# A change to a kernel

A Trainium2 kernel in raw Bass. Each change is traced through the code before it is run; then its result is given, and at the end why.

## The inputs

From the reference program:

~~~python
kernel_name = 'mk_seq_preln_d2_jaxref_r8_e4fa82'
~~~

The reference program's inputs, by name, type and shape:

~~~text
L0_attn_x: float32 [2, 1024, 256]
L0_attn_norm_w: float32 [256]
L0_attn_norm_b: float32 [256]
L0_attn_x_proj_w: float32 [256, 256]
L0_attn_dt_proj_w: float32 [256, 128]
L0_attn_dt_proj_b: float32 [256]
L0_attn_A_log: float32 [256, 64]
L0_attn_D_param: float32 [256]
L0_attn_out_proj_w: float32 [256, 256]
L0_ffn_Wg: float32 [256, 8]
L0_ffn_w1: float32 [8, 256, 1024]
L0_ffn_w2: float32 [8, 1024, 256]
L1_attn_Wq: float32 [256, 256]
L1_attn_bq: float32 [256]
L1_attn_Wk: float32 [256, 256]
L1_attn_bk: float32 [256]
L1_attn_Wv: float32 [256, 256]
L1_attn_bv: float32 [256]
L1_attn_Wo: float32 [256, 256]
L1_attn_bo: float32 [256]
L1_ffn_w_gate: float32 [1024, 256]
L1_ffn_w_up: float32 [1024, 256]
L1_ffn_w_down: float32 [256, 1024]
~~~

## The kernel

This version passes the check below. Parts that the changes do not touch are left out, as marked.

~~~python
from contextlib import ExitStack
from math import gcd
import numpy as np
import concourse.bass as bass
from concourse import mybir
P = 128
F32 = mybir.dt.float32
BF16 = mybir.dt.bfloat16
U32 = mybir.dt.uint32
ALU = mybir.AluOpType
ACT = mybir.ActivationFunctionType
AX = mybir.AxisListType
BATCH, SEQ, D = 2, 1024, 256
TOK = BATCH * SEQ
TILES = TOK // P
DH = D // P
RANK, STATE, CSPAN = 128, 64, 64
EXPERTS, FF = 8, 1024
CAP = -(-5 * TOK * 2 // (4 * EXPERTS))
SLOTS = EXPERTS * CAP
# ... lines 21 to 26 stand in the diff
        self.q, self.met = q, {}
    def wait_ge(self, sem, value):
        if value > self.met.get(id(sem), 0):
            self.q.wait_ge(sem, value)
            self.met[id(sem)] = value
class Tally:
    def __init__(self, sem):
        self.sem, self.n = sem, 0
    def up(self, by=1):
        self.n += by
        return by
class Kit:
    def __init__(self, nc, ctx):
        self.nc, self.ctx, self.named = nc, ctx, {}
        self.pe, self.act, self.dve = Queue(nc.tensor), Queue(nc.scalar), Queue(nc.vector)
        self.pool, self.sp = Queue(nc.gpsimd), Queue(nc.sync)
# ... lines 43 to 46 left out
        self.dve_own = Tally(self.sem("dve_own"))
        self.act_own = Tally(self.sem("act_own"))
    def sem(self, name):
        if name not in self.named:
            self.named[name] = self.ctx.enter_context(self.nc.semaphore("s_" + name))
        return self.named[name]
    def sb(self, name, shape, dt=F32, ctx=None):
        return (ctx or self.ctx).enter_context(self.nc.sbuf_tensor(name, shape, dt))
    def dram(self, name, shape, dt=F32):
        return self.nc.dram_tensor(name, shape, dt).ap()
class BankTable:
    def __init__(self, k, banks, keys):
        self.of, count = {}, k.products
        for u, key in enumerate(keys):
# ... lines 61 to 66 left out
    def bank(self, key):
        return self.banks[self.of[key][0]]
# ... lines 69 to 71 left out
    def is_evac(self, key):
        b, n = self.of[key]
        return self.evac[b], n + 1
# ... lines 75 to 79 left out
    def evacs(self, key):
        return self.evac[self.of[key][0]], 1
T = 64
CHUNKS = TOK // T
CPB = SEQ // T
G = 16
GROUPS = P // G
ROWG = 4
RCH = P // ROWG
LAG = 2
S = 8
# ... lines 91 to 95 left out
def build(nc, a, out):
    with ExitStack() as ctx:
        k = Kit(nc, ctx)
        sem = k.sem
        s = dict(parts_d=k.dram("parts_d", [NP, DH, P, TOK], BF16),
# ... lines 101 to 108 stand in the diff
        s |= dict(zip(("norm_w", "norm_b", "skip_w", "dt_b", "bq"), (cols[:, i, :] for i in range(5))))
        s["cols"] = cols
        k.pool.q.memset(s["eps"][:, :], EPS)
        k.pool.q.memset(s["one"][:, :], 1.0).then_inc(sem("ones"), 1)
# ... lines 113 to 119 stand in the diff
            selective_scan(k, a, s)
            nc.all_engine_barrier()
        rest(k, a, out, s)
PREPARE = (("moments", (0,)), ("scale", 0), ("turn", 0), ("moments", (1, 2, 3)), ("project", 0), ("scale", 1), ("softplus", 0),
           ("sum", 0), ("turn", 1), ("split", 0), ("project", 1), ("scale", 2), ("softplus", 1),
# ... lines 125 to 127 left out
    for step, blk in PREPARE:
# ... lines 129 to 137 left out
def load_rows(k, s, c):
# ... lines 139 to 142 left out
    for at in range(S):
        k.sp.q.dma_start(s["xdiag"][NP * DH * at:NP * DH * (at + 1), buf, :, at // 2].rearrange("r b d e -> r b (d e)"),
                         x_src[at]).then_inc(ld, 16)
    for dh in range(DH):
        k.sp.q.dma_start(s["bstat"][dh:ROWS:DH, buf, :, STATE * dh:STATE * (dh + 1)], b_src).then_inc(ld, 16)
    for g in range(ROWG):
        src = s["parts_d"][:, :, RCH * g:RCH * (g + 1), t].rearrange("k h p t -> (k h) p t")
        k.sp.q.dma_start(s["rows"][32 * g:32 * g + NP * DH, buf, :, :], src).then_inc(ld, 16)
# ... lines 151 to 155 left out
def prepare(k, a, s):
    pe, act, dve, pool, sp, sem = k.pe, k.act, k.dve, k.pool, k.sp, k.sem
    ident = s["ident"]
    with ExitStack() as ctx:
        sb = lambda name, shape, dt=F32: k.sb(name, shape, dt, ctx)
# ... lines 161 to 166 left out
        for n in range(2):
            dt_parts.append(sb(f"dt_parts{n}", [P, 3, DH, 512], BF16))
            x_parts.append(sb(f"x_parts{n}", [P, 3, 8 * D + 2], BF16))
            if n == 0:
# ... lines 171 to 176 left out
                mom = sb("mom", [P, TILES, 2])
                var = sb("var", [P, TILES])
        b_parts = sb("b_parts", [P, 4, 4, 3, STATE], BF16)
        x1 = sb("x1n", [P, TILES // 2, D])
# ... lines 181 to 185 left out
        rstd = sb("rstd", [P, 2, TILES])
        x_in = a["x"].rearrange("b (i p) d -> p (b i) d", p=P)
        table = BankTable(k, 8, prepare_products())
        tiles_of = lambda blk: range(4 * blk, 4 * blk + 4)
# ... lines 190 to 197 left out
        def on_sp():
# ... lines 199 to 203 left out
            for step, blk in PREPARE:
# ... lines 205 to 208 left out
                elif step == "split":
                    st = sem(f"parts_st{blk % 2}")
# ... lines 211 to 234 left out
        def on_pool():
            for n in range(2):
                ins = pool.q.memset(x_parts[n][:, :, :].bitcast(F32), 0.0)
            ins.then_inc(sem("words_zero"), 1)
            pool.q.memset(s["bstat"][:, :, :, :].bitcast(F32), 0.0)
            pool.q.memset(s["rows"][:, :, :, :].bitcast(F32), 0.0).then_inc(sem("diag_zero"), 1)
            pool.q.memset(s["zero"][:, :], 0.0)
            pool.q.memset(s["cstat"][:, :, :], 0.0).then_inc(sem("zeroed"), 1)
            pool.q.memset(s["xdiag"][:, 1].bitcast(F32), 0.0).then_inc(sem("xdiag_zero1"), 1)
            pool.wait_ge(sem("a_lo"), 1)
            for j in range(3):
                pool.q.dma_start(s["decay_parts_d"][j].rearrange("h p n -> p h n"), a_parts[:, j, :, :]
                                 ).then_inc(sem("a_parts_st"), 16)
            pool.wait_ge(sem("xh"), 1)
            pool.q.memset(s["astat"][:, :, :].bitcast(F32), 0.0).then_inc(sem("astat_zero"), 1)
            pool.wait_ge(sem("a_parts_st"), 48)
            pool.wait_ge(sem("astat_zero"), 1)
            for g in range(ROWG):
                for dh in range(DH):
                    for j, (first, n) in enumerate(((0, 3), (6, 2), (10, 1))):
                        row = 32 * g + first + dh
                        pool.q.dma_start(
                            s["astat"][row:row + 2 * n - 1:2, RCH * g:RCH * (g + 1), dh * STATE:(dh + 1) * STATE],
                            s["decay_parts_d"][j:j + 1, dh, RCH * g:RCH * (g + 1), :].broadcast_to([n, RCH, STATE])
                        ).then_inc(sem("astat_ld"), 16)
            for blk in range(4):
                x_dst = s["x_parts_d"][t5_of(blk)].rearrange("(u p i) m d e -> u p i m (d e)", u=2, i=2)
                for j, made in enumerate(("hi", "mid", "lo")):
                    for u in range(2):
                        if blk == 3 and j == 2:
                            continue
                        pool.wait_ge(sem("x_" + made), 2 * blk + u + 1)
                        for m, (moving, _) in enumerate(INPUT_PAIRS):
                            if moving == j:
                                pool.q.dma_start(x_dst[u, :, :, m, :], x_words(blk, u, j)
                                                 ).then_inc(sem(f"x_st{blk % 2}"), 16)
        def on_act():
            own = k.act_own
# ... lines 273 to 288 left out
                act.q.activation(sd[:, 0, t], mom[:, t, 1], ACT.Sqrt, bias=s["eps"][:, 0:1]).then_inc(sem("p_sd"), 1)
                act.wait_ge(sem("p_var"), n + 1)
                act.q.activation(sd[:, 1, t], var[:, t], ACT.Sqrt, bias=s["eps"][:, 0:1]).then_inc(sem("p_sd"), 1)
            def turn(blk):
                if blk >= 2:
                    act.wait_ge(sem("dtx"), blk - 1)
                for dh in range(DH):
                    key = ("xn", blk, dh)
                    act.wait_ge(*table.is_full(key))
                    act.q.activation(xn_t[:, blk % 2, dh, :], table.bank(key)[:, :], ACT.Identity, bias=s["norm_b"][:, dh:dh + 1],
                                     scale=s["norm_w"][:, dh:dh + 1]).then_inc(*table.evacs(key))
# ... lines 300 to 357 left out
        def on_dve():
            own = k.dve_own
# ... lines 360 to 392 left out
            def scale(blk):
# ... lines 394 to 396 left out
                for once, made in ((True, "x1n"), (False, "xh")):
                    for i in tiles_of(blk):
                        dst = x1[:, i % (TILES // 2), :] if once else xa[:, i, :]
# ... lines 400 to 540 left out
NR = 4
HS = 5
ZEROS = 4
CT = P // T
# ... lines 545 to 565 left out
def scan_schedule():
# ... lines 567 to 599 left out
    for gi in range(TOTAL + GROUPS + LAG + len(TILE_END)):
# ... lines 601 to 614 left out
        c_read, step = divmod(gi - LAG, GROUPS)
# ... lines 616 to 618 left out
        for at, what in TILE_END:
            ended, rest = divmod(gi - LAG - GROUPS - len(Y_STEPS) - at, GROUPS * CT)
            if rest == GROUPS * (CT - 1) and 0 <= ended < TILES:
                yield from finish(ended, what)
        if j == 0 and 1 <= c < CHUNKS - 1:
            yield ("load_parts", c + 1)
        if gi == GROUPS + 2:
# ... lines 626 to 632 stand in the diff
    while routing:
# ... lines 634 to 644 stand in the diff
        tri_f, tri = sb("r_tri_f", [P, 2, P]), sb("r_tri", [P, 2, P], BF16)
        decay = sb("decay", [P, NB, G, T])
# ... lines 647 to 651 left out
        y_sb = sb("y_sb", [P, 2, P])
        y_t = sb("y_t", [P, DH, P])
# ... lines 654 to 659 stand in the diff
        top_i = sb("r_top_i", e3, U32)
        top_f = sb("r_top_f", [P, NR, 2])
        red_ = sb("r_red", [P, 3, NR])
        ones = sb("r_ones", [P, NR])
        before = sb("r_before", [P, EXPERTS])
        rows, xdiag, bstat, x_flat = s["rows"], s["xdiag"], s["bstat"], a["x"].rearrange("b s d -> (b s) d")
# ... lines 666 to 671 left out
        n_carried = lambda gi: gi + 1 - GROUPS * (gi // (GROUPS * CPB) + 1)
        half_slot = lambda c, half: (2 * c + half) % HS
        first_d = lambda j, half: 64 * (j // 4) + 32 * half + 8 * (j % 4)
# ... lines 675 to 681 stand in the diff
            def load_epilogue(i):
# ... lines 683 to 690 left out
            for kind, *x in schedule:
                if kind == "load_parts":
                    c = x[0]
                    sp.wait_ge(sem("inputs"), GROUPS * (c - 1))
# ... lines 695 to 700 left out
                elif kind == "resid":
                    c = x[0]
                    sp.wait_ge(sem("z_free"), x1_at[c])
                    sp.q.dma_start(s["x1_d"][c * P:(c + 1) * P, :], x1o[:, c % NR, :]).then_inc(sem(f"x1_st{c % NR}"), 16)
                elif kind == "load_epilogue":
                    load_epilogue(x[0])
                elif kind == "load_weights":
# ... lines 708 to 719 stand in the diff
                        for w, name in zip(expert_weights(s["shared"]), ("w1", "w2")):
                            sp.q.dma_start(w[:, e], a[name][e]).then_inc(sem(f"w_expert{e}"), 16)
            for i in range(NR):
                sp.wait_ge(sem(f"x1_st{i}"), 16 * (TILES // NR))
        def on_pe():
# ... lines 725 to 736 left out
            def stream(gi):
# ... lines 738 to 746 left out
                for half in range(2):
                    d = slice(first_d(j, half), first_d(j, half) + 8)
                    for b in range(BLKS):
                        to = per_d(bank_in[gi % 2])[:, 8 * half:8 * half + 8, S * b:S * (b + 1)]
# ... lines 751 to 753 left out
            def y(c, js):
                if js[0] == 0:
                    pe.wait_ge(sem("scan"), GROUPS * (c + 1))
# ... lines 757 to 780 left out
            for kind, *x in schedule:
# ... lines 782 to 803 left out
                elif kind == "tr":
# ... lines 805 to 811 stand in the diff
                    ins.then_inc(sem("r_xT"), 1)
# ... lines 813 to 830 left out
        def on_act():
# ... lines 832 to 857 left out
            sds, exps, tiles, firsts = Tally(sem("r_mom")), Tally(sem("r_sub")), Tally(sem("r_xT")), Tally(sem("first"))
            for kind, *x in schedule:
# ... lines 860 to 875 left out
                elif kind == "y_out":
# ... lines 877 to 880 left out
                    for th in range(CT):
                        for half in range(2):
                            at = half_slot(CT * i + th, half) > half_slot(CT * i + th, 1 - half)
# ... lines 884 to 910 left out
        def on_dve():
            own = k.dve_own
# ... lines 913 to 917 left out
            def scan(gi):
# ... lines 919 to 934 left out
                dve.q.tensor_tensor_scan(
                    out=h[:, half_slot(c, half), ch:ch + G, :].rearrange("p d t -> p (d t)"),
                    data0=decay[:, gi % NB, :, :].rearrange("p d t -> p (d t)"), data1=bank_in[gi % 2],
                    initial=0.0, op0=ALU.mult, op1=ALU.add).then_inc(sem("scan"), 1)
            def done(ins):
                ins.then_inc(own.sem, own.up())
# ... lines 941 to 943 left out
            for kind, *x in schedule:
# ... lines 945 to 950 left out
                if kind == "resid":
# ... lines 952 to 954 left out
                    if c >= NR:
                        dve.wait_ge(sem(f"x1_st{c % NR}"), 16 * (c // NR))
# ... lines 957 to 964 left out
                blk, args = x[0], x[1:]
                first, n = ROUTED[blk]
                at, n3, b3 = first % NR, n * EXPERTS, [P, n, EXPERTS]
                logit, prob, place, kept, tmp, cum, cs, top = (
                    v[:, 0:n, :] for v in (logit_, prob_, place_, kept_, tmp_, cum_, cs_, top_))
                hots = (oh0_[:, 0:n, :], oh1_[:, 0:n, :])
                red, ind, tiles = red_[:, :, 0:n], ind_[:, 0:n, :], slice(first, first + n)
# ... lines 972 to 983 left out
                elif kind == "rstd":
                    sds.up()
                    dve.wait_ge(sds.sem, sds.n)
                    done(dve.q.reciprocal(rstd[:, 0:n], sd[:, 0:n]))
                elif kind == "norm":
                    settle()
                    dve.wait_ge(sem("r_mom"), blk + 1)
# ... lines 991 to 999 stand in the diff
                    dve.wait_ge(logits.sem, logits.n)
                    dve.q.tensor_copy(logit[:, args[0], :], bank_z[:, 256:256 + EXPERTS]).then_inc(sem("z_free"), 1)
                    z_logit = args[1] + 1
# ... lines 1003 to 1020 left out
                elif kind == "top":
# ... lines 1022 to 1024 left out
                    done(ins)
                elif kind == "index":
                    settle()
                    for i in range(n):
                        ins = dve.q.max_index(top_i[:, i, :], top[:, i, :], prob[:, i, :])
# ... lines 1030 to 1035 stand in the diff
                    for j in range(2):
                        ins = dve.q.tensor_tensor(hots[j], per_expert(erow[:, 0, :]), per_tile(top_f[:, 0:n, j]), ALU.is_equal)
                    done(ins)
                elif kind == "ind":
                    settle()
                    dve.q.tensor_tensor(ind[:, :, :], hots[0], hots[1], ALU.add).then_inc(sem("r_ind"), 1)
                elif kind == "place":
# ... lines 1043 to 1045 left out
                    dve.q.tensor_copy(flat(place), bank_z[:, 256:256 + n3]).then_inc(sem("z_free"), 1)
# ... lines 1047 to 1066 left out
                elif kind in ("pick", "keep"):
                    settle()
                    done(dve.q.tensor_tensor(tmp[:, :, :], hots[args[0]], place[:, :, :] if kind == "pick" else kept[:, :, :],
                                             ALU.mult))
                elif kind in ("where", "keeps"):
                    settle()
# ... lines 1073 to 1079 stand in the diff
                    settle()
                    dve.q.tensor_scalar(slots[:, args[0], tiles], red[:, 2, :], float(SLOTS), None, ALU.add
                                        ).then_inc(sem("r_slot"), 1)
        def on_pool():
            wait_prepared(k, pool)
            pool.q.memset(ones[:, :], 1.0)
            pool.q.memset(before[:, :], 0.0)
            for kind, *x in schedule:
# ... lines 1088 to 1094 stand in the diff
                    pool.wait_ge(sem("exp"), 2 * gi + 2)
                    if c % CPB:
                        n, whole = n_carried(gi), carry[:, gi % NB, :]
                        half, ch = divmod(G * j, P // 2)
                        pool.wait_ge(sem("scan"), gi - GROUPS + 1)
                        if n > NB:
                            pool.wait_ge(sem("handed_on"), n - NB)
                        pool.q.tensor_tensor(whole, first, h[:, half_slot(c - 1, half), ch:ch + G, T - 1], ALU.mult
                                             ).then_inc(sem("carry_made"), 1)
                        pool.wait_ge(sem("z_free"), u0_at[c])
                        pool.wait_ge(sem("carry_made"), 2 * n - 1)
                        d = 64 * half + 8 * (j % 4)
                        own = u0[:, c % 2, d:d + 64].rearrange("p (h i) -> p h i", h=2)[:, :, 0:8]
                        pool.q.tensor_tensor(whole.rearrange("p (h i) -> p h i", h=2), whole.rearrange("p (h i) -> p h i", h=2), own,
                                             ALU.add).then_inc(sem("carry_made"), 1)
                        pool.wait_ge(sem("carry_made"), 2 * n)
                    pool.q.memset(first, 0.0).then_inc(sem("carried"), 1)
# ... lines 1112 to 1118 stand in the diff
                        in_=xl[:, first % NR + i, :], in_offset=None, bounds_check=SLOTS - 1, oob_is_err=False
                    ).then_inc(sem("scattered"), 16)
            pool.wait_ge(sem("scattered"), 32 * TILES)
        on_sp()
        on_act()
        on_pe()
        on_dve()
        on_pool()
def expert_weights(shared):
    half = P * P // 4
# ... lines 1129 to 1138 stand in the diff
    half_cap = CAP // 2
    ident = s["ident"]
    t_keys = lambda e: [("t", e, dh, first, n) for dh in range(DH) for first, n in ((0, 4), (4, 1))]
    u_keys = lambda e: [("u", e, f, c) for f in range(FT) for c in range(2)]
    d_keys = lambda e: [("d", e, st) for st in range(ST)]
# ... lines 1144 to 1146 left out
    table = BankTable(k, 8, order)
    on_act = {key for u, key in enumerate(order) if u % 2 == 0}
# ... lines 1149 to 1153 left out
    def on_pe():
        def transposes(e):
            pe.wait_ge(sem(f"xd_ld{e % 2}"), 16 * (e // 2 + 1))
# ... lines 1157 to 1163 left out
        def up(e):
            weights_here(pe, e, "w1")
            for key in t_keys(e):
                pe.wait_ge(*table.is_evac(key))
            for key in u_keys(e):
                _, _, f, c = key
                pe.wait_ge(*table.is_free(key))
                for dh in range(DH):
                    ins = pe.q.matmul(table.bank(key)[:, 0:half_cap], w1[:, e % 2, dh, f * P:(f + 1) * P],
                                      xdt[:, e % 2, dh, c * half_cap:(c + 1) * half_cap], start=dh == 0, stop=dh == 1)
                ins.then_inc(*table.fulls(key))
        def down(e):
            weights_here(pe, e, "w2")
            for key in u_keys(e):
                pe.wait_ge(*table.is_evac(key))
            for key in d_keys(e):
                st = key[2]
# ... lines 1181 to 1200 left out
    def wait_room(q, key):
# ... lines 1202 to 1205 left out
            q.wait_ge(*table.is_full(("u", e - 2, FT - 1, 1)))
# ... lines 1207 to 1213 stand in the diff
                dst, n = place(key)
                wait_room(act, key)
# ... lines 1216 to 1237 stand in the diff
            if e >= 2:
                sp.wait_ge(*table.is_full(u_keys(e - 2)[-1]))
                sp.q.dma_start(w1[:, e % 2, :, :], a["w1"][e]).then_inc(sem(f"w1_ld{e % 2}"), 16)
                sp.wait_ge(*table.is_full(d_keys(e - 2)[-1]))
                sp.q.dma_start(w2[:, e % 2, :, :], a["w2"][e]).then_inc(sem(f"w2_ld{e % 2}"), 16)
# ... lines 1243 to 1261 stand in the diff
        x1 = sb("x1", [P, TILES, D])
        wts = dict(wq=sb("wq", [P, DH, D]), wkv=sb("wkv", [P, DH, 2 * D]), wo=sb("wo", [P, DH, D]),
                   brow=sb("brow", [P, 3, D]),
                   c_decay_row=sb("dec_row", [P, SEQ]), c_decay_col=sb("dec_col", [P, TILES // BATCH]),
                   c_mask=sb("mask", [P, P]),
                   w_gu=sb("wgu", [P, 2, DH, FF]), w_down=sb("wd", [P, FT, D]))
        def later():
            k.sp.q.dma_start(x1[:, :, :], s["x1_d"].rearrange("(i p) d -> p i d", p=P)).then_inc(k.sem("x1_ld"), 16)
            for name, tile in wts.items():
                k.sp.q.dma_start(tile[tuple(slice(None) for _ in tile.shape)], a[name]).then_inc(k.sem("w_rest"), 16)
# ... lines 1272 to 1274 left out
        with ExitStack() as ctx:
            second_layer(k, s, ctx, x1, wts, out)
# ... lines 1277 to 1283 stand in the diff
          ("attend", 2), ("attend", 3), ("gate_up", 0), ("norm", ("m", 1)), ("ao", 2), ("ao", 3)]
for _blk in range(BLOCKS):
    SECOND += ([("gate_up", _blk)] if _blk else [])
    SECOND += ([("tr", ("m", _blk + 1))] if _blk + 1 < BLOCKS else [])
    SECOND += ([("norm", ("m", _blk + 2))] if _blk + 2 < BLOCKS else [])
    SECOND += [("down", _blk)]
def second_products():
    for step, x in SECOND:
# ... lines 1292 to 1298 left out
        elif step == "ao":
            yield from (("ao", i) for i in range(NT * x, NT * x + NT))
        elif step == "gate_up":
            yield from (("g", x, f, j) for f in range(FT) for j in range(2))
        elif step == "down":
            yield from (("d", i) for i in range(NT * x, NT * x + NT))
# ... lines 1305 to 1311 stand in the diff
    xl = sb("xl", [P, 2, NT, D])
    xt = sb("xt", [P, 2, DH, 512])
    qt = sb("qt", [P, 2, TOK])
# ... lines 1315 to 1319 left out
    at = sb("at", [P, 2, 2, 512])
# ... lines 1321 to 1323 left out
    stats, mom = sb("l2_stats", [P, 2, TILES, 6]), sb("l2_mom", [P, 2, TILES, 2])
    sd, rstd = sb("l2_sd", [P, 2, TILES]), sb("l2_rstd", [P, 2, TILES])
    warm = sb("warm", [P, 1])
    out_v = out.rearrange("b (i p) d -> p (b i) d", p=P)
    table = BankTable(k, 6, second_products())
    bank_kv = k.banks[6:8]
    tiles_of = lambda blk: range(NT * blk, NT * (blk + 1))
# ... lines 1331 to 1350 stand in the diff
    def on_dve():
        own = k.dve_own
        dve.wait_ge(sem("w_rest"), all_weights)
# ... lines 1354 to 1366 stand in the diff
            for i in tiles:
                if w:
                    dve.wait_ge(*table.is_evac(("ao", i)))
                else:
                    dve.wait_ge(sem("x2"), i + 1)
                ins = dve.q.bn_stats(stats[:, w, i, :], xb[:, i, :])
            ins.then_inc(own.sem, own.up())
            dve.wait_ge(own.sem, own.n)
# ... lines 1375 to 1379 left out
            dve.q.reciprocal(rstd[:, w, t], sd[:, w, t]).then_inc(own.sem, own.up())
            dve.wait_ge(own.sem, own.n)
# ... lines 1382 to 1387 left out
        def qkv(blk):
            pos = 512 * blk % SEQ
            t5 = slice(512 * blk, 512 * (blk + 1))
            for hh in range(2):
                dve.wait_ge(*table.is_evac(("q", blk, hh)))
                dve.q.tensor_tensor(qt[:, hh, t5], qt[:, hh, t5], dec_row[:, pos:pos + 512], ALU.mult
                                    ).then_inc(sem("q_decayed"), 1)
            for i in tiles_of(blk):
# ... lines 1396 to 1400 left out
                dve.q.tensor_tensor(kv[:, w, 0, :], bank[:, 0:D], brow[:, 0, :], ALU.add).then_inc(own.sem, own.up())
                k_biased = own.n
                dve.q.tensor_tensor(va[:, w, :, 0:P], bank[:, D:2 * D].rearrange("p (h e) -> p h e", h=2),
                                    brow[:, 1, :].rearrange("p (h e) -> p h e", h=2), ALU.add
                                    ).then_inc(*table.evacs(key))
                dve.wait_ge(own.sem, k_biased)
                dve.q.tensor_scalar(kv[:, w, 1, :], kv[:, w, 0, :], 0.0, dec_col[:, i % PER_SEQ:i % PER_SEQ + 1],
                                    ALU.max, ALU.mult).then_inc(sem("kv_ready"), 1)
# ... lines 1409 to 1416 left out
        def attend(blk):
            for hh in range(2):
                kd, kn = ("den", blk, hh), ("num", blk, hh)
                dve.wait_ge(*table.is_full(kd))
                dve.q.tensor_scalar(den[:, hh, :], table.bank(kd)[:, :], 1e-6, None, ALU.add).then_inc(*table.evacs(kd))
                dve.wait_ge(*table.is_evac(kd))
                dve.q.reciprocal(den[:, hh, :], den[:, hh, :]).then_inc(own.sem, own.up())
                dve.wait_ge(own.sem, own.n)
                dve.wait_ge(*table.is_full(kn))
                if blk >= 2:
                    dve.wait_ge(*table.is_full(("ao", NT * (blk - 2) + NT - 1)))
                dve.q.tensor_tensor(at[:, blk % 2, hh, :], table.bank(kn)[:, :], den[:, hh, :], ALU.mult
                                    ).then_inc(*table.evacs(kn))
        def attention_out(blk):
            for i in tiles_of(blk):
# ... lines 1432 to 1434 left out
                dve.q.tensor_tensor(xb[:, i, :], table.bank(key)[:, 0:D], x1[:, i, :], ALU.add
                                    ).then_inc(*table.evacs(key))
        def gate_up(blk):
            for f in range(FT):
                key = ("g", blk, f, 1)
                dve.wait_ge(*table.is_evac(("g", blk, f, 0)))
                dve.wait_ge(*table.is_full(key))
                if blk >= 2:
                    dve.wait_ge(*table.is_full(("d", NT * (blk - 2) + NT - 1)))
                dve.q.tensor_tensor(gt[:, blk % 2, f, :], table.bank(key)[:, :], sil[:, f % 2, :], ALU.mult
                                    ).then_inc(*table.evacs(key))
        def down(blk):
            for n, i in enumerate(tiles_of(blk)):
# ... lines 1448 to 1451 left out
                dve.q.tensor_tensor(o[:, blk % 2, n, :], table.bank(key)[:, 0:D], xb[:, i, :], ALU.add
                                    ).then_inc(*table.evacs(key))
        for step, x in SECOND:
# ... lines 1455 to 1468 left out
                gate_up(x)
# ... lines 1470 to 1475 stand in the diff
            w, blk, no = int(key[0] == "m"), key[1], norm_no[key]
            t = slice(NT * blk, NT * (blk + 1))
            act.wait_ge(sem("l2_mom"), no + 1)
            act.q.activation(sd[:, w, t], mom[:, w, t, 1], ACT.Sqrt, bias=eps[:, 0:1]).then_inc(sem("l2_sd"), 1)
        def transposes(key):
            no = norm_no[key]
            for dh in range(DH):
                kt = ("t", key, dh)
                act.wait_ge(*table.is_full(kt))
                if no >= 2:
                    kind, blk = key_no[no - 2]
                    act.wait_ge(*table.is_full(("kv", NT * blk + NT - 1) if kind == "a" else ("g", blk, FT - 1, 1)))
                act.q.copy(xt[:, no % 2, dh, :], table.bank(kt)[:, :]).then_inc(*table.evacs(kt))
        for step, x in SECOND:
# ... lines 1490 to 1495 left out
            elif step == "qkv":
                for hh in range(2):
                    key = ("q", x, hh)
                    act.wait_ge(*table.is_full(key))
                    act.q.activation(qt[:, hh, 512 * x:512 * (x + 1)], table.bank(key)[:, :], ACT.Relu,
                                     bias=s["bq"][:, hh:hh + 1]).then_inc(*table.evacs(key))
            elif step == "gate_up":
                for f in range(FT):
                    key = ("g", x, f, 0)
                    act.wait_ge(*table.is_full(key))
                    if f >= 2 or x:
                        act.wait_ge(*table.is_evac(("g", x, f - 2, 1) if f >= 2 else ("g", x - 1, f + FT - 2, 1)))
                    act.q.activation(sil[:, f % 2, :], table.bank(key)[:, :], ACT.Silu).then_inc(*table.evacs(key))
    def on_pe():
# ... lines 1510 to 1520 left out
        def qkv(blk):
            u = norm_no["a", blk] % 2
            for dh in range(DH):
                pe.wait_ge(*table.is_evac(("t", ("a", blk), dh)))
# ... lines 1525 to 1558 left out
        def attention_out(blk):
            for hh in range(2):
                pe.wait_ge(*table.is_evac(("num", blk, hh)))
# ... lines 1562 to 1568 left out
        def gate_up(blk):
            u = norm_no["m", blk] % 2
            for dh in range(DH):
                pe.wait_ge(*table.is_evac(("t", ("m", blk), dh)))
# ... lines 1573 to 1580 left out
        def down(blk):
            for f in range(FT):
                pe.wait_ge(*table.is_evac(("g", blk, f, 1)))
# ... lines 1584 to 1590 left out
        for step, x in SECOND:
# ... lines 1592 to 1599 left out
            elif step == "gate_up":
                gate_up(x)
# ... lines 1602 to 1607 stand in the diff
                sp.wait_ge(*table.is_evac(("d", i - 1)))
                sp.wait_ge(*table.is_evac(("d", i)))
                sp.q.dma_start(out_v[:, i - 1:i + 1, :], o[:, blk % 2, n - 1:n + 1, :]
                               ).then_inc(sem(f"out_st{blk % 2}"), 16)
        for b in range(2):
            sp.wait_ge(sem(f"out_st{b}"), 32 * (BLOCKS // 2))
# ... lines 1614 to 1618 left out
def lay_out(v):
    f = np.ascontiguousarray
    halves_t = lambda w: w.T.reshape(DH, P, w.shape[0]).transpose(1, 0, 2)
    col = lambda w: w.reshape(DH, P).T
# ... lines 1623 to 1636 left out
    decay = np.exp(-pos / np.float32(SEQ)).astype(np.float32)
    head = np.arange(P) // DK
    bk, bv, bo = (v["L1_attn_" + n] for n in ("bk", "bv", "bo"))
    z |= {
# ... lines 1641 to 1646 stand in the diff
        "w_gate8": v["L0_ffn_Wg"].reshape(DH, P, EXPERTS).transpose(1, 0, 2),
        "w1": v["L0_ffn_w1"].reshape(EXPERTS, DH, P, FF).transpose(0, 2, 1, 3),
        "w2": v["L0_ffn_w2"].reshape(EXPERTS, FT, P, D).transpose(0, 2, 1, 3),
# ... lines 1650 to 1668 left out
~~~

## The check

Each version is built for the chip and then run in the instruction-level simulator with its race detector on. The run must end, and the outputs must be finite and agree with the reference within bounds. A version can fail by a data race, a semaphore race, a deadlock, NaN or inf, wrong values, a read of memory that it has not written, or a refusal by the build. The simulator fills memory that was never written with NaN and refuses most reads of bytes that still belong to an earlier tile. The race detector takes semaphore waits and drains, with what follows from them, as order. Queue order serves between TensorE's matmuls and transposes, except in the row-tile case below; on another engine it does not order a compute instruction's write after an earlier compute instruction's read, whatever the distance. It also counts as data races, when nothing orders them, two engines on one PSUM bank and 32-partition quadrant, reads included; two matmuls from different row tiles of one tiling mode into one bank and quadrant; and two Pool instructions in which different Q7 cores both read or both write the same 16 partitions, the cores being counted from each operand's start partition. A wait on an engine's compute instruction covers its earlier compute instructions. Most reads of SBUF or PSUM bytes last written under another tensor's name are refused, padding included.

## Change 1, to the kernel above

~~~diff
--- before.py
+++ after.py
@@ -21,6 +21,8 @@
 ST = CAP // P
 FT = FF // P
 HEADS, DK = 16, 16
+TOKEN, TOP, GATE = D, D + 1, D + 2
+DX = D + 4
 EPS = 1e-5
 class Queue:
     def __init__(self, q):
@@ -101,8 +103,8 @@
                  x_parts_d=k.dram("x_parts_d", [TOK, NP, D, 2], BF16), b_parts_d=k.dram("b_parts_d", [TOK, NP, STATE], BF16),
                  decay_parts_d=k.dram("decay_parts_d", [3, DH, P, STATE], BF16),
                  skip_d=k.dram("skip_d", [P, DH, TOK]), x1_d=k.dram("x1_d", [TOK, D]),
-                 disp_d=k.dram("disp_d", [SLOTS + 1, D]), eout_d=k.dram("eout_d", [SLOTS + 1, D]),
-                 ident=k.sb("ident", [P, P]), eps=k.sb("eps", [P, 1]), gates=k.sb("gates", [P, 2, TILES]),
+                 disp_d=k.dram("disp_d", [SLOTS, DX]), picked_d=k.dram("picked_d", [2 * TOK, D]),
+                 ident=k.sb("ident", [P, P]), eps=k.sb("eps", [P, 1]),
                  slots=k.sb("slots", [P, 2, TILES], U32), shared=k.sb("shared", [P, P * P // 2]),
                  one=k.sb("one", [P, 1]))
         cols = k.sb("cols", [P, 5, DH])
@@ -113,7 +115,7 @@
         with ExitStack() as scan_ctx:
             sb = lambda name, shape, dt=F32: k.sb(name, shape, dt, scan_ctx)
             s |= dict(cmat=sb("cmat", [P, BATCH, CSPAN]), cstat=sb("cstat", [P, CSPAN, 32]),
-                      rows=sb("rows", [P, 2, RCH, T], BF16), zero=sb("zero", [P, D]),
+                      rows=sb("rows", [P, 2, RCH, T], BF16), zero=sb("zero", [P, DX]),
                       xdiag=sb("xdiag", [P, 2, BLKS, S // 2, P, 2], BF16), bstat=sb("bstat", [P, 2, BLKS, P], BF16),
                       astat=s["shared"][:, :].bitcast(BF16).rearrange("p (c m) -> p c m", m=P))
             prepare(k, a, s)
@@ -626,7 +628,7 @@
             yield from (("load_epilogue", 0), ("load_weights",))
         if gi == 2 * GROUPS + 2:
             yield ("load_epilogue", 1)
-        if j == GROUPS // 2 and 4 <= c < 4 + ZEROS:
+        if j == GROUPS // 2 and 4 <= c < 4 + 2 * ZEROS:
             yield ("zero_slots", c - 4)
         if gi == TOTAL - 1:
             yield ("load_experts",)
@@ -634,11 +636,11 @@
         yield from advance()
 def selective_scan(k, a, s):
     pe, act, dve, pool, sp, sem = k.pe, k.act, k.dve, k.pool, k.sp, k.sem
-    ident, eps, gates, slots = s["ident"], s["eps"], s["gates"], s["slots"]
+    ident, eps, slots = s["ident"], s["eps"], s["slots"]
     with ExitStack() as ctx:
         sb = lambda name, shape, dt=F32: k.sb(name, shape, dt, ctx)
         h = sb("h", [P, HS, P // 2, T])
-        x1o, xl = sb("x1o", [P, NR, D]), sb("r_xl", [P, NR, D])
+        x1o, xl = sb("x1o", [P, NR, D]), sb("r_xl", [P, NR, DX])
         logit_, prob_, oh0_, oh1_, place_, kept_, tmp_, cum_, cs_, top_ = (
             sb("r_" + n, [P, NR, EXPERTS]) for n in ("logit", "prob", "oh0", "oh1", "place", "kept", "tmp", "cum", "cs", "top"))
         xt = sb("r_xt", [P, DH, P])
@@ -654,6 +656,7 @@
         e3 = [P, NR, EXPERTS]
         wg = sb("r_wg", [P, DH, EXPERTS])
         erow = sb("r_erow", [P, 2, EXPERTS])
+        token = sb("r_token", [P, 1, TILES])
         stats, mom = sb("r_stats", [P, NR, 6]), sb("r_mom", [P, NR, 2])
         sd, rstd = sb("r_sd", [P, NR]), sb("r_rstd", [P, NR])
         ind_ = sb("r_ind", e3, BF16)
@@ -675,7 +678,8 @@
         weights = ((w_out, "w_out", "w_out"),
                    (wg, "w_gate8", "route_w"),
                    (tri_f, "c_tri", "route_w"),
-                   (erow, "c_erow", "route_w"))
+                   (erow, "c_erow", "route_w"),
+                   (token, "c_token", "route_w"))
         per_d = lambda bank: bank.rearrange("p (d t) -> p d t", t=T)
         flat = lambda t: t.rearrange("p i e -> p (i e)")
         def on_sp():
@@ -708,12 +712,17 @@
                     for tile, name, done in weights:
                         sp.q.dma_start(tile[:, :, :], a[name]).then_inc(sem(done), 16)
                 elif kind == "zero_slots":
-                    n, rows = x[0], SLOTS // ZEROS
                     sp.wait_ge(sem("zeroed"), 1)
-                    sp.q.dma_start(s["disp_d"][rows * n:rows * (n + 1), :].rearrange("(p r) d -> p r d", p=P),
-                                   s["zero"][:, :].unsqueeze(1).broadcast_to([P, rows // P, D])).then_inc(sem("zeros"), 16)
-                    if n == 0:
-                        sp.q.dma_start(s["eout_d"][SLOTS:SLOTS + 1, :], s["zero"][0:1, :]).then_inc(sem("zeros"), 16)
+                    if x[0] < ZEROS:
+                        n, rows = x[0], SLOTS // ZEROS
+                        sp.q.dma_start(s["disp_d"][rows * n:rows * (n + 1), :].rearrange("(p r) d -> p r d", p=P),
+                                       s["zero"][:, :].unsqueeze(1).broadcast_to([P, rows // P, DX])
+                                       ).then_inc(sem("zeros"), 16)
+                    else:
+                        n, rows = x[0] - ZEROS, 2 * TOK // ZEROS
+                        sp.q.dma_start(s["picked_d"][rows * n:rows * (n + 1), :].rearrange("(p r) d -> p r d", p=P),
+                                       s["zero"][:, 0:D].unsqueeze(1).broadcast_to([P, rows // P, D])
+                                       ).then_inc(sem("picked_zeros"), 16)
                 elif kind == "load_experts":
                     sp.wait_ge(sem("inputs"), TOTAL)
                     for e in range(2):
@@ -805,7 +814,7 @@
                     blk, i, z = x
                     at = ROUTED[blk][0] % NR
                     pe.wait_ge(normed.sem, blk + 1)
-                    pe.wait_ge(sem("route_w"), 48)
+                    pe.wait_ge(sem("route_w"), 64)
                     pe.wait_ge(sem("z_free"), z)
                     for dh in range(DH):
                         ins = pe.q.transpose(bank_z[:, dh * P:(dh + 1) * P], xl[:, at + i, dh * P:(dh + 1) * P], ident[:, :])
@@ -991,9 +1000,11 @@
                     if blk and at == 0:
                         dve.wait_ge(sem("scattered"), 32 * first)
                     for i in range(n):
-                        ins = dve.q.tensor_scalar(xl[:, at + i, :], x1o[:, at + i, :], mom[:, i, 0:1], rstd[:, i:i + 1],
+                        ins = dve.q.tensor_scalar(xl[:, at + i, 0:D], x1o[:, at + i, :], mom[:, i, 0:1], rstd[:, i:i + 1],
                                                   ALU.subtract, ALU.mult)
                     ins.then_inc(sem("r_normed"), 1)
+                    dve.wait_ge(sem("route_w"), 64)
+                    dve.q.tensor_copy(xl[:, at:at + n, TOKEN], token[:, 0, tiles])
                     n_normed += 1
                 elif kind == "logit":
                     logits.up()
@@ -1030,6 +1041,7 @@
                     done(ins)
                 elif kind == "float":
                     settle()
+                    dve.q.tensor_copy(xl[:, at:at + n, TOP], top_i[:, 0:n, 0])
                     done(dve.q.tensor_copy(top_f[:, 0:n, :], top_i[:, 0:n, 0:2]))
                 elif kind == "hot":
                     settle()
@@ -1073,7 +1085,7 @@
                     done(dve.q.tensor_reduce(red[:, int(kind == "keeps"), :], tmp[:, :, :], AX.X, ALU.add))
                 elif kind == "gate":
                     settle()
-                    dve.q.tensor_tensor(gates[:, args[0], tiles], top[:, :, args[0]], red[:, 1, :], ALU.mult)
+                    dve.q.tensor_tensor(xl[:, at:at + n, GATE + args[0]], top[:, :, args[0]], red[:, 1, :], ALU.mult)
                     done(dve.q.scalar_tensor_tensor(red[:, 2, :], red[:, 0, :], float(-SLOTS), red[:, 1, :], ALU.add,
                                                     ALU.mult))
                 elif kind == "slot":
@@ -1088,7 +1100,7 @@
                 if kind == "stream":
                     gi = x[0]
                     if gi == GROUPS * CPB // 4:
-                        pool.wait_ge(sem("route_w"), 48)
+                        pool.wait_ge(sem("route_w"), 64)
                         pool.q.tensor_copy(tri[:, :, :], tri_f[:, :, :]).then_inc(sem("tri"), 1)
                     c, j = divmod(gi, GROUPS)
                     first = decay[:, gi % NB, :, 0]
@@ -1112,7 +1124,7 @@
                 elif kind == "scatter":
                     blk, i, j = x
                     first, t = ROUTED[blk][0], ROUTED[blk][0] + i
-                    pool.wait_ge(sem("zeros"), 16 * (ZEROS + 1))
+                    pool.wait_ge(sem("zeros"), 16 * ZEROS)
                     pool.wait_ge(sem("r_slot"), 2 * blk + 2)
                     pool.q.indirect_dma_start(
                         out=s["disp_d"], out_offset=bass.IndirectOffsetOnAxis(ap=slots[:, j, t:t + 1], axis=0),
@@ -1129,10 +1141,13 @@
     return (shared[:, 0:half].rearrange("p (e h f) -> p e h f", e=2, h=DH),
             shared[:, half:].rearrange("p (e f d) -> p e f d", e=2, f=FT))
 def experts(k, a, s, ctx, later):
-    pe, act, dve, sp, sem = k.pe, k.act, k.dve, k.sp, k.sem
+    pe, act, dve, pool, sp, sem = k.pe, k.act, k.dve, k.pool, k.sp, k.sem
     sb = lambda name, shape, dt=F32: k.sb(name, shape, dt, ctx)
     w1, w2 = expert_weights(s["shared"])
-    xd = sb("xd", [P, 2, ST, D])
+    xd = sb("xd", [P, 2, ST, DX])
+    second = sb("second", [P, EXPERTS, ST])
+    gate = sb("gate", [P, EXPERTS, ST])
+    to_f, to = sb("to_f", [P, EXPERTS, ST]), sb("to", [P, EXPERTS, ST], U32)
     xdt = sb("xdt", [P, 2, DH, CAP])
     hid = sb("hid", [P, 2, FT, CAP])
     eo = sb("eo", [P, 2, ST, D])
@@ -1207,7 +1222,7 @@
         elif kind == "u":
             q.wait_ge(*table.is_full(("d", e - 2, ST - 1)))
         else:
-            q.wait_ge(sem(f"eo_st{e % 2}"), 16 * (e // 2))
+            q.wait_ge(sem(f"eo_st{e % 2}"), 16 * ST * (e // 2))
     def on_act_engine():
         for key in order:
             if key in on_act:
@@ -1216,22 +1231,46 @@
                 act.wait_ge(*table.is_full(key))
                 if key[0] == "u":
                     act.q.activation(dst, table.bank(key)[:, 0:n], ACT.Relu).then_inc(*table.evacs(key))
+                elif key[0] == "d":
+                    act.wait_ge(sem("slot_info"), key[1] + 1)
+                    act.q.activation(dst, table.bank(key)[:, 0:n], ACT.Copy, scale=gate[:, key[1], key[2]:key[2] + 1]
+                                     ).then_inc(*table.evacs(key))
                 else:
                     act.q.copy(dst, table.bank(key)[:, 0:n]).then_inc(*table.evacs(key))
     def on_dve():
+        own = k.dve_own
+        def done(ins):
+            ins.then_inc(own.sem, own.up())
+            dve.wait_ge(own.sem, own.n)
+        def slot_info(e):
+            col = lambda i: xd[:, e % 2, :, i]
+            dve.wait_ge(sem(f"xd_ld{e % 2}"), 16 * (e // 2 + 1))
+            done(dve.q.tensor_scalar(second[:, e, :], col(TOP), float(e), None, ALU.not_equal))
+            dve.q.scalar_tensor_tensor(to_f[:, e, :], second[:, e, :], float(TOK), col(TOKEN), ALU.mult, ALU.add)
+            done(dve.q.tensor_tensor(gate[:, e, :], col(GATE + 1), col(GATE), ALU.subtract))
+            dve.q.tensor_scalar(to[:, e, :], to_f[:, e, :], float(2 * TOK), None, ALU.add)
+            done(dve.q.tensor_tensor(gate[:, e, :], gate[:, e, :], second[:, e, :], ALU.mult))
+            dve.q.tensor_tensor(gate[:, e, :], gate[:, e, :], col(GATE), ALU.add).then_inc(sem("slot_info"), 1)
         for key in order:
+            if key == u_keys(key[1])[0] or key == u_keys(key[1])[1] and u_keys(key[1])[0] in on_act:
+                slot_info(key[1])
             if key not in on_act:
                 dst, n = place(key)
                 wait_room(dve, key)
                 dve.wait_ge(*table.is_full(key))
                 if key[0] == "u":
                     dve.q.tensor_scalar(dst, table.bank(key)[:, 0:n], 0.0, None, ALU.max).then_inc(*table.evacs(key))
+                elif key[0] == "d":
+                    dve.wait_ge(sem("slot_info"), key[1] + 1)
+                    dve.q.tensor_scalar(dst, table.bank(key)[:, 0:n], gate[:, key[1], key[2]:key[2] + 1], None, ALU.mult
+                                        ).then_inc(*table.evacs(key))
                 else:
                     dve.q.tensor_copy(dst, table.bank(key)[:, 0:n]).then_inc(*table.evacs(key))
     def on_sp():
         def load(e):
             if e >= 2:
                 sp.wait_ge(*table.is_full(t_keys(e - 2)[-1]))
+                sp.wait_ge(sem("slot_info"), e - 1)
             sp.q.dma_start(xd[:, e % 2, :, :],
                            s["disp_d"][e * CAP:(e + 1) * CAP, :].rearrange("(s p) d -> p s d", p=P)
                            ).then_inc(sem(f"xd_ld{e % 2}"), 16)
@@ -1243,19 +1282,24 @@
         load(0)
         load(1)
         later()
+        for e in range(2, EXPERTS):
+            load(e)
+    def on_pool():
+        pool.wait_ge(sem("picked_zeros"), 16 * ZEROS)
         for e in range(EXPERTS):
+            pool.wait_ge(sem("slot_info"), e + 1)
             for key in d_keys(e):
-                sp.wait_ge(*table.is_evac(key))
-            sp.q.dma_start(s["eout_d"][e * CAP:(e + 1) * CAP, :].rearrange("(s p) d -> p s d", p=P),
-                           eo[:, e % 2, :, :]).then_inc(sem(f"eo_st{e % 2}"), 16)
-            if e + 2 < EXPERTS:
-                load(e + 2)
-        for e in range(2):
-            sp.wait_ge(sem(f"eo_st{e}"), 16 * (EXPERTS // 2))
+                st = key[2]
+                pool.wait_ge(*table.is_evac(key))
+                pool.q.indirect_dma_start(
+                    out=s["picked_d"], out_offset=bass.IndirectOffsetOnAxis(ap=to[:, e, st:st + 1], axis=0),
+                    in_=eo[:, e % 2, st, :], in_offset=None, bounds_check=2 * TOK - 1, oob_is_err=False
+                ).then_inc(sem(f"eo_st{e % 2}"), 16)
     on_sp()
     on_pe()
     on_act_engine()
     on_dve()
+    on_pool()
 def rest(k, a, out, s):
     with ExitStack() as keep:
         sb = lambda name, shape, dt=F32: k.sb(name, shape, dt, keep)
@@ -1277,7 +1321,7 @@
 NT = 4
 BLOCKS = TILES // NT
 PER_SEQ = TILES // BATCH
-SECOND = [("gather", 0), ("gather", 1), ("ready", 0), ("tr", ("a", 0)), ("ready", 1), ("gather", 2), ("gather", 3),
+SECOND = [("ready", 0), ("tr", ("a", 0)), ("ready", 1),
           ("qkv", 0), ("tr", ("a", 1)), ("ready", 2), ("qkv", 1), ("bias", 0), ("bias", 1), ("heads", 0),
           ("tr", ("a", 2)), ("attend", 0), ("qkv", 2), ("ready", 3), ("attend", 1), ("ao", 0), ("tr", ("a", 3)),
           ("ao", 1), ("norm", ("m", 0)), ("qkv", 3), ("bias", 2), ("bias", 3), ("heads", 1), ("tr", ("m", 0)),
@@ -1305,7 +1349,7 @@
 def second_layer(k, s, ctx, x1, wts, out):
     pe, act, dve, pool, sp, sem = k.pe, k.act, k.dve, k.pool, k.sp, k.sem
     sb = lambda name, shape, dt=F32: k.sb(name, shape, dt, ctx)
-    gates, slots, ident, eps = s["gates"], s["slots"], s["ident"], s["eps"]
+    ident, eps = s["ident"], s["eps"]
     wq, wkv, wo, brow, dec_row, dec_col, mask, wgu, wd = wts.values()
     xb = sb("xb", [P, TILES, D])
     got = sb("got", [P, 2, 2, NT, D])
@@ -1331,20 +1375,15 @@
     norm_no = {("a", b): b for b in range(BLOCKS)} | {("m", b): BLOCKS + b for b in range(BLOCKS)}
     key_no = {n: key for key, n in norm_no.items()}
     all_weights = 16 * len(wts)
+    def placed(q):
+        for i in range(2):
+            q.wait_ge(sem(f"eo_st{i}"), 16 * ST * (EXPERTS // 2))
     def on_pool():
+        placed(pool)
         pool.q.memset(va[:, :, :, P:P + 1], 1.0).then_inc(sem("va_ones"), 1)
         pool.wait_ge(sem("w_rest"), all_weights)
         for step, x in SECOND:
-            if step == "gather":
-                if x >= 2:
-                    pool.wait_ge(sem("x2"), NT * (x - 1))
-                for n, i in enumerate(tiles_of(x)):
-                    for j in range(2):
-                        pool.q.indirect_dma_start(
-                            out=got[:, x % 2, j, n, :], out_offset=None, in_=s["eout_d"],
-                            in_offset=bass.IndirectOffsetOnAxis(ap=slots[:, j, i:i + 1], axis=0)
-                        ).then_inc(sem(f"gather{i % 8}"), 16)
-            elif step == "bias":
+            if step == "bias":
                 for i in tiles_of(x):
                     pool.wait_ge(sem("x2"), i + 1)
                     pool.q.tensor_tensor(x1[:, i, :], xb[:, i, :], brow[:, 2, :], ALU.add).then_inc(sem("x2b"), 1)
@@ -1354,13 +1393,14 @@
         dve.wait_ge(sem("x1_ld"), 16)
         dve.wait_ge(sem("va_ones"), 1)
         def combine(blk):
-            for n, i in enumerate(tiles_of(blk)):
-                dve.wait_ge(sem(f"gather{i % 8}"), 32 * (i // 8 + 1))
-                dve.q.scalar_tensor_tensor(xb[:, i, :], got[:, blk % 2, 0, n, :], gates[:, 0, i:i + 1], x1[:, i, :],
-                                           ALU.mult, ALU.add).then_inc(own.sem, own.up())
-                dve.wait_ge(own.sem, own.n)
-                dve.q.scalar_tensor_tensor(xb[:, i, :], got[:, blk % 2, 1, n, :], gates[:, 1, i:i + 1], xb[:, i, :],
-                                           ALU.mult, ALU.add).then_inc(sem("x2"), 1)
+            flat = lambda v: v.rearrange("p n d -> p (n d)")
+            tiles = slice(NT * blk, NT * (blk + 1))
+            dve.wait_ge(sem(f"got{blk % 2}"), 32 * (blk // 2 + 1))
+            dve.q.tensor_tensor(flat(xb[:, tiles, :]), flat(got[:, blk % 2, 0, :, :]), flat(x1[:, tiles, :]), ALU.add
+                                ).then_inc(own.sem, own.up())
+            dve.wait_ge(own.sem, own.n)
+            dve.q.tensor_tensor(flat(xb[:, tiles, :]), flat(got[:, blk % 2, 1, :, :]), flat(xb[:, tiles, :]), ALU.add
+                                ).then_inc(sem("x2"), NT)
         def norm(key):
             w, blk, no = int(key[0] == "m"), key[1], norm_no[key]
             tiles = tiles_of(blk)
@@ -1470,6 +1510,7 @@
             elif step == "down":
                 down(x)
     def on_act():
+        placed(act)
         act.wait_ge(sem("w_rest"), all_weights)
         act.q.activation(warm[:, :], eps[:, 0:1], ACT.Sqrt)
         def norm(key):
@@ -1602,6 +1643,14 @@
             elif step == "down":
                 down(x)
     def on_sp():
+        placed(sp)
+        for blk in range(BLOCKS):
+            if blk >= 2:
+                sp.wait_ge(sem("x2"), NT * (blk - 1))
+            for j in range(2):
+                at = TOK * j + 512 * blk
+                sp.q.dma_start(got[:, blk % 2, j, :, :], s["picked_d"][at:at + 512, :].rearrange("(n p) d -> p n d", p=P)
+                               ).then_inc(sem(f"got{blk % 2}"), 16)
         for blk in range(BLOCKS):
             for n in (1, 3):
                 i = NT * blk + n
@@ -1641,6 +1690,7 @@
         "c_tri": np.stack([np.triu(np.ones((P, P)), 1), np.ones((P, P))], 1).astype(np.float32),
         "c_erow": np.broadcast_to(np.stack([np.arange(EXPERTS), CAP * np.arange(EXPERTS)]).astype(np.float32),
                                   (P, 2, EXPERTS)),
+        "c_token": (np.arange(TOK).reshape(TILES, P).T[:, None, :] - 2 * TOK).astype(np.float32),
         "c_decay_row": np.broadcast_to(decay, (P, SEQ)),
         "c_decay_col": decay.reshape(SEQ // P, P).T,
         "c_mask": (head[:, None] == head[None, :]).astype(np.float32),
~~~

### Trace

1. Hunks in order:
   - Constants TOKEN=256, TOP=257, GATE=258, DX=260.
   - `disp_d` becomes [SLOTS, 260], `picked_d` [4096, 256] replaces `eout_d`, and `gates` goes.
   - `zero` widens to [P, DX].
   - `zero_slots` steps double.
   - `xl` widens and a `token` tile is loaded on `route_w` (48 to 64).
   - SP zeroes `disp_d` on `zeros` and `picked_d` on `picked_zeros`.
   - DVE writes token, top and gate columns of `xl`.
   - The scatter waits `zeros` 16*ZEROS.
   - `experts` gains `second`, `gate`, `to_f`, `to`, and a DVE `slot_info` with a semaphore of that name.
   - d evacuations scale by `gate`.
   - `load` waits `slot_info`.
   - Pool scatters `eo` into `picked_d` on `eo_st`.
   - The second layer drops gathers, adds `placed`, and loads `got` by SP on `got0`/`got1`.
   - `c_token` is added on the host.

2. Does each dispatched row have its four extra columns before the scatter? Token is copied in "norm" after `route_w` 64; top in "float" after `settle()`; gates at columns 258 and 259 in "gate", followed by `done`. Pool waits `r_slot` at `2 * blk + 2`, a later DVE increment than all of these, and a wait covers earlier instructions. Reuse of `xl` at `at == 0` sits behind `scattered` 32*first. Four tiles on `route_w` give 16*4=64, which matches all three waits.

3. Are the addresses right? The token column holds t-4096. `to_f` = second*2048 + t - 4096, and `to` adds 4096, so 0..4095 for a filled slot. A zeroed slot gives 4096 or 6144, above `bounds_check=2 * TOK - 1`, and is dropped. `got` reads rows 2048*j + 512*blk, which agrees. Gate selection, second*(g1-g0)+g0, is right. Values agree.

4. Inside one `slot_info` call: `second` is closed by `done` before its reads. The `done` on gate also covers `to_f`, read next. Each gate rewrite follows a `done`. The last increments `slot_info`. One call is ordered.

5. How many calls are made per expert? The DVE loop is `for key in order:`, over every key, those of the scalar engine included. The condition is `key == u_keys(key[1])[0] or key == u_keys(key[1])[1] and u_keys(key[1])[0] in on_act`. It stands before `if key not in on_act`. The first operand is therefore true at the first u key whichever engine owns that key. If that key is in `on_act`, the second u key triggers another call.

6. Is the first u key ever in `on_act`? `on_act` holds keys at even positions of `order`. CAP = 640, so ST=5; FT=8. An expert has 4 t keys, 16 u keys and 5 d keys, 25 in all. The lines that build `order` are left out. Before u(0)[0] only t keys can sensibly stand, since d(0) needs all of u(0); whole groups of four give an even position, say 4. It is then in `on_act`, and expert 0 runs `slot_info` twice. With 25 keys per expert the parity alternates, so a regular order doubles about half the experts.

7. Semaphore values: expert 0 brings `slot_info` to 1 and then 2, expert 1 to 3, expert 2 to 4 and 5. Consumers assume e+1. Scalar, Vector and Pool users of `gate` and `to` also wait for the d bank. The d matmuls wait for evacuation of every u key, u(e)[1] included, which DVE does after its second call. Those users stay ordered by that chain.

8. Before its `xd` DMA, SP's `load(e)` has only `table.is_full(t_keys(e - 2)[-1])` and `slot_info` e-1. For e=2: `slot_info` >= 1 is met by the first call for expert 0. The DMA then writes `xd[:, 0, :, :]`, columns 256..259 included. The second call for expert 0 reads `col(TOP)`, `col(TOKEN)` and `col(GATE)` of the same buffer 0. Its wait `xd_ld0` 16 was already met and is not emitted again; it would not order the read before load(2) anyway. SP's printed work between is `load(1)` and `later()`, whose printed lines wait for nothing on DVE. Read and write are unordered.

9. For e=3: `load(3)` needs `slot_info` >= 2, met by expert 0's second call. DVE's `slot_info(1)`, at u(1)[0], reads `xd[:, 1]` later. The other wait, t(1) full, is a PE fact and says nothing of that DVE read. So load(3) can overwrite buffer 1 before expert 1's tokens and gates are read. This is a second unordered pair, and in bad timing it would also spoil values. The lead persists or grows: load(5) needs 4, already met by the first call of expert 2, ahead of `slot_info(3)`.

10. `zero` and `picked_zeros`: the old Pool wait covered every DMA reading `zero`. Now the `picked_d` zeroing is waited for only in the experts' `on_pool`, after `scan_ctx` is closed and `rest` has allocated over that space. SP's weight loads there carry no wait on `picked_zeros`. The Trainium skill's page on DMA says two DMAs on one queue are not ordered; only completion semaphores order. Whether the left-out lines or the barrier supply an order cannot be read here, so this is a possible second fault of the same kind.

11. `eo_st` counts: five scatters each add 16; expert 2's evacuation waits 80, meaning all of expert 0. `placed` waits 320 = 16*5*4. `got` waits 32*(blk//2+1), and block 2's load waits `x2` 4, from `combine(0)`. These agree. Pool does not touch PSUM, and the per-partition scale of Copy is a legal operand.

12. Weighing: no wait cycle appears, since the early `slot_info` only releases waiters sooner. The first fault met is the unordered overwrite of `xd` by load(2) or load(3) against DVE's reads of its slot columns. It follows from the doubled call under any order that starts with whole t groups, and the race detector goes by order, not timing. A data race is the forecast.

Verdict before the run: it fails with a data race (chance of passing: 6 in 100).

### Result

The version failed with a data race.

~~~text
RaceCondition: Single-core race (core 0)
WRITE(xd) without proper synchronization with prior op READ(xd) which is DVE instruction #715, but this WRITE is only synchronized with DVE instructions through #714. The current op is SDMA packets on HWDGE queue of SP (qSPDynamicHW) engines 0,1,2,3,4,5,6,7,8,9,10,11,12,13,14,15 (#573 on engine 0).
Prior Instruction I-19449 : DVE TensorScalarPtr out=[dt.float32@second_set:[[40, 128], [1, 5]]] in=[dt.float32@xd_set+257:[[2600, 128], [260, 5]], 0] op0=AluOpType.not_equal reverse0=False op1=AluOpType.bypass reverse1=False apply_transpose=False is_tensor_scalar_addr=False is_scalar_tensor_tensor=False is_tensor_tensor_scan=False negate_second_output=False  update:S[s_dve_own]++1
Current Instruction I-18295 :  SP DMACopy wait:S[s_slot_info]>=1 out=[dt.float32@xd_set:[[2600, 128], [260, 5], [1, 260]]] in=[dt.float32@disp_d_set+332800:[[260, 128], [33280, 5], [1, 260]]] queue=qSPDynamicHW mode=Copy oob_is_err=True cce_op=AluOpType.bypass single_packet=False ant_dge_precooked=True  update:S[s_xd_ld0]+=16
~~~

## Trying a fix

Steps 5 to 8 found this: DVE #715 is the not_equal opening expert 0's second `slot_info`, reading `xd` at column 257; `load(2)` waited only for `s_slot_info` >= 1, covering DVE through #714. One call per expert must be restored; `e - 1` and `e + 1` count so.

~~~diff
--- before.py
+++ after.py
@@ -1253,5 +1253,5 @@
             dve.q.tensor_tensor(gate[:, e, :], gate[:, e, :], col(GATE), ALU.add).then_inc(sem("slot_info"), 1)
         for key in order:
-            if key == u_keys(key[1])[0] or key == u_keys(key[1])[1] and u_keys(key[1])[0] in on_act:
+            if key == u_keys(key[1])[0]:
                 slot_info(key[1])
             if key not in on_act:
~~~

Each expert's first u key occurs once in `order`, so count e + 1 now means expert e's call is finished, and `load(e)` at e - 1 follows every read of its buffer. No tile or wait is added. The remaining risk is step 10's `zero`, though the later `x1_st` stores on SP's queue, spread over the same engines and awaited, should follow its reads. A later fault in the second layer may also have been hidden. Chance of passing: 84 in 100.

The patched version passed the check.

The run confirms that one `slot_info` call per expert removes the race, and that nothing behind it trips the check; the patched version was not run on a chip. It is a cure: no wait is added and no part of the change given up. That the first u key "occurs once in `order`" rests on left-out lines. The pass does not prove separately the forecast's reason why `zero` is safe.

## Why change 1 failed

A count is a release only if its n-th increment follows the last read it stands for. Here `load(e)` relies on it with its wait for e - 1. Before the change only PE's `transposes(e)` is seen to wait for a load of `xd`, and the wait on the last t key covers it. On a chip `slot_info` is the only printed order between that DMA and these DVE reads, so a late read could take expert 2's tokens and gates.

The trace in hindsight. Steps 5, 6 and 8 decided it: the doubled call, and `load(2)` released by the first increment. Step 6 rests on the left-out lines that build `order`: "say 4" and "about half the experts" are a guess. The message shows a second call for expert 0; no run counts the other experts, so step 7's values for experts 1 and 2 are a guess too. Step 9's `load(3)` and `load(5)` pairs follow from the same count and were not reported. Step 10's doubt about `picked_zeros` is settled for the checker: the patched version keeps those lines and passes. Its words that only completion semaphores order two DMAs on one queue are too wide: within one ring a later packet's write comes after an earlier packet's read. The later `x1_st` stores split over 128 partitions as the zeroing does, and SP waits for them before the printed `nc.all_engine_barrier()`, so the reads of `zero` have ended there.

To carry over. When a producer is called inside a loop over all keys and its consumers wait for a fixed count per expert, count how often the condition is true per expert, then test the buffer's refill wait against the last call's reads.
